# A change to a kernel

A Trainium2 kernel in raw Bass. Each change is traced through the code before it is run; then its result is given, and at the end why.

## The inputs

The reference program's inputs, by name, type and shape:

~~~text
L0_attn_x: float32 [1, 4096, 256]
L0_attn_Wq: float32 [256, 256]
L0_attn_bq: float32 [256]
L0_attn_Wk: float32 [256, 256]
L0_attn_bk: float32 [256]
L0_attn_Wv: float32 [256, 256]
L0_attn_bv: float32 [256]
L0_attn_Wo: float32 [256, 256]
L0_attn_bo: float32 [256]
L0_attn_dp_w1: float32 [256, 128]
L0_attn_dp_b1: float32 [128]
L0_attn_ln_g: float32 [128]
L0_attn_ln_b: float32 [128]
L0_attn_dp_w2: float32 [128, 1]
L0_attn_dp_b2: float32 [1]
L0_attn_g_w1: float32 [1, 16]
L0_attn_g_b1: float32 [16]
L0_attn_g_w2: float32 [16, 1]
L0_attn_g_b2: float32 [1]
L0_ffn_w_shared_in: float32 [256, 512]
L0_ffn_w_shared_out: float32 [256, 256]
L0_ffn_w1_shared: float32 [256, 512]
L0_ffn_w2: float32 [8, 256, 256]
L0_ffn_w_gate: float32 [256, 8]
L0_ffn_gate_bias: float32 [8]
L0_c: float32 [1, 256]
L0_wmod: float32 [256, 1536]
L1_attn_Wq: float32 [256, 256]
L1_attn_Wk: float32 [256, 256]
L1_attn_Wv: float32 [256, 256]
L1_attn_Wb: float32 [256, 4]
L1_attn_Wgamma: float32 [256, 4]
L1_attn_rot_logit: float32 [4]
L1_attn_conv_q: float32 [256, 4]
L1_attn_conv_k: float32 [256, 4]
L1_attn_conv_v: float32 [256, 4]
L1_attn_o_norm_w: float32 [64]
L1_attn_Wo: float32 [256, 256]
L1_attn_frac_conv_w: float32 [4, 256, 2]
L1_attn_frac_gate_w: float32 [256, 1]
L1_attn_frac_gate_b: float32 [1]
L1_attn_mixer_norm_w: float32 [256]
L1_ffn_weight_q: int8 [256, 256]
L1_ffn_weight_scale: float32 [256]
L1_ffn_bias: float32 [256]
L1_c: float32 [1, 256]
L1_wmod: float32 [256, 1536]
~~~

## The kernel

This version passes the check below. Parts that the changes do not touch are left out, as marked.

~~~python
import concourse.bass as bass
from concourse import mybir
from contextlib import ExitStack
F32 = mybir.dt.float32
BF16 = mybir.dt.bfloat16
ACT = mybir.ActivationFunctionType
ALU = mybir.AluOpType
AX = mybir.AxisListType
P = 128
S, E = 4096, 256
T = S // P
G = S // 512
# ... lines 13 to 28 left out
def setup(nc, k, d, sb, sem):
# ... lines 30 to 45 left out
    with ExitStack() as st:
# ... lines 47 to 71 left out
        def _(dve):
# ... lines 73 to 86 left out
            nc.vector.tensor_scalar(k["cb1"][:], rowp[:, 4, 0:E], 1.0, None, ALU.add)
            nc.vector.tensor_copy(k["sb1"][:], rowp[:, 5, 0:E]).then_inc(v_done, 1)
            dve.wait_ge(v_done, 2)
            for l in (0, 1):
                for w in (1, 4):
                    nc.vector.tensor_scalar(k[f"mod{l}"][:, 2 * w:2 * w + 2], k[f"mod{l}"][:, 2 * w:2 * w + 2],
                                            1.0, None, ALU.add)
# ... lines 94 to 96 left out
            nc.vector.tensor_scalar(tmp[:], tmp[:], -1.0, None, ALU.add).then_inc(v_done, 1)
# ... lines 98 to 114 left out
def project(nc, k, d, sem, x_res, v17, HD, qk_dram):
# ... lines 116 to 121 left out
    with ExitStack() as st:
        def sb(n, s, t=F32):
            return st.enter_context(nc.sbuf_tensor(f"project_{n}", s, t))
        def ps(n, s, t=F32):
            return st.enter_context(nc.psum_tensor(f"project_{n}", s, t))
# ... lines 127 to 137 left out
        tp = ps("tp", [P, EH, 512]); qkp = ps("qkp", [P, 2, 512]); vhp = ps("vhp", [P, 4, 512])
# ... lines 139 to 142 left out
        held = sem("aggr_held")
        sheld = sem("project_sp_held")
# ... lines 145 to 147 left out
        def _(sp):
# ... lines 149 to 157 left out
            with sp.Fori(0, G) as g:
                cols = bass.ds(g * 512, 512)
                sp.wait_ge(ad, A(g, "hi_3"))
                sp.sem_inc(sheld, 1)
# ... lines 162 to 170 left out
        def _(act):
# ... lines 172 to 185 left out
            def parts(g, more):
                for m in range(4):
# ... lines 188 to 195 left out
                    nc.scalar.activation(mid[:, m, :], r1[:, m, :], ACT.Copy).then_inc(ad, 1)
# ... lines 197 to 207 left out
        def _(pool):
            nc.gpsimd.memset(eps[:], LN_EPS)
            nc.gpsimd.memset(v17[:, :, :, DH:DH + 1], 1.0).then_inc(pd, 4)
            with pool.Fori(0, G) as g:
                for m in range(4):
                    pool.wait_ge(ad, A(g, f"mid_{m}"))
                    pool.wait_ge(lo_out, 16 * g + 16)
                    nc.gpsimd.tensor_tensor(lo[:, m, :], r1[:, m, :], mid[:, m, :], ALU.subtract).then_inc(pd, 1)
        @block.vector
        def _(dve):
            def normalise(g):
                xt = x_res[:, bass.ds(g * J, J), :]
# ... lines 220 to 224 left out
                dve.sem_inc(held, 1)
# ... lines 226 to 232 left out
                for j in range(J):
                    last = nc.vector.tensor_scalar(xn[:, j, :], xt[:, j, :], mv[:, j, 0:1], rs[:, j:j + 1],
                                                   ALU.subtract, ALU.mult)
                last.then_inc(fvd, 1)
            def rest(g, m):
                dve.wait_ge(ad, A(g, f"hi_{m}"))
                dve.wait_ge(pd, 4 * g + m + 1)
                nc.vector.scalar_tensor_tensor(r1[:, m, :], qkp[:, m % 2, :], bqk[:, m:m + 1], hi[:, m, :],
                                               ALU.add, ALU.subtract).then_inc(vd, 1)
            def values(g):
                for j in range(J):
                    dve.wait_ge(md, M(g, f"vh_{j}"))
                    nc.vector.tensor_copy(v17[:, bass.ds(g * J + j, 1), :, 0:DH],
# ... lines 246 to 249 left out
                dve.sem_inc(held, 1)
# ... lines 251 to 256 left out
                for j in range(J):
                    last = nc.vector.tensor_scalar(HD[:, bass.ds(g * J + j, 1), :],
                                                   vhp[:, j, E:E + HID].rearrange("p (o c) -> p o c", o=1),
                                                   hmv[:, j, 0:1], hrs[:, j:j + 1], ALU.subtract, ALU.mult)
# ... lines 261 to 308 left out
class Gate:
# ... lines 310 to 334 left out
    def on_pool(self, pool):
# ... lines 336 to 338 left out
        def sum_over(a, width, done):
            while width > 1:
                width //= 2
                nc.gpsimd.tensor_tensor(a[:, :, 0:width], a[:, :, 0:width], a[:, :, width:2 * width],
                                        ALU.add).then_inc(pd, 1)
# ... lines 344 to 348 left out
        nc.gpsimd.tensor_tensor(HD[:], HD[:], row(1), ALU.add).then_inc(pd, 1)
# ... lines 350 to 353 left out
        nc.gpsimd.tensor_scalar(HD[:, :, 0:1], HD[:, :, 0:1], self.g2[:, 0:1], None, ALU.add).then_inc(pd, 1)
# ... lines 355 to 357 left out
        nc.gpsimd.tensor_tensor(G1[:], G1[:], wide(1), ALU.add).then_inc(pd, 1)
# ... lines 359 to 367 left out
def attention(nc, k, d, sem, v17, qk_dram, ot_dram, gate=None, later_loads=None, after_max=None):
# ... lines 369 to 405 left out
    with ExitStack() as st:
        def sb(n, s, t=F32):
            return st.enter_context(nc.sbuf_tensor(f"attn_{n}", s, t))
        def ps(n, s, t=F32):
            return st.enter_context(nc.psum_tensor(f"attn_{n}", s, t))
# ... lines 411 to 419 left out
        ES = [ps(f"ES{b}", [P, BLK]) for b in range(2)]
        MS = [ps(f"MS{b}", [P, 512]) for b in range(3)]
        OP = ps("OP", [P, 512])
        held = sem("pool_held")
# ... lines 424 to 429 left out
        sheld = sem("attn_sp_held")
        block = st.enter_context(nc.Block())
        @block.sync
        def _(sp):
# ... lines 434 to 436 left out
            def load(h, b):
                for r in range(6):
                    sp.dma_start(KX[b][DH * r:DH * r + DH, :],
                                 qk_dram[KPARTS[r]][bass.ds(E + h * DH, DH), :]).then_inc(loaded[b], 16)
                    sp.dma_start(QX[b][DH * r:DH * r + DH, :],
                                 qk_dram[QPARTS[r]][bass.ds(h * DH, DH), :]).then_inc(loaded[b], 16)
            def store(h, s, j, c, landed):
                sp.dma_start(ot_dram[bass.ds(h * (DH + 1), DH + 1), 512 * c:512 * c + 512],
                             OS[s][32 * j:32 * j + DH + 1, :]).then_inc(landed, 16)
            def turn(h, b, more):
                for j in reversed(range(TILES)):
                    sp.wait_ge(o_evac, 5 * h + 5 - j)
                    sp.sem_inc(sheld, 1)
                    store(h, 0, j, CH - 1 - j, first_out[j])
                if more:
                    sp.wait_ge(exp_scores, HALVES * h + HALVES)
                    sp.sem_inc(sheld, 1)
                    load(h + NB, b)
                sp.wait_ge(o_evac, 5 * h + 6)
                sp.sem_inc(sheld, 1)
# ... lines 457 to 474 left out
        def _(pool):
            for b in range(NB):
                nc.gpsimd.memset(KX[b][ROWS:MAXR, :], 1.0).then_inc(ready, 1)
            def split_max(h, b, taken):
                pool.wait_ge(pv_done, STEPS * h + STEPS)
                nc.gpsimd.tensor_copy(VH[b][:].rearrange("p t (o c) -> p t o c", o=1),
                                      v17[:, :, bass.ds(h, 1), :]).then_inc(v_copied, 1)
                pool.wait_ge(max_taken, taken)
                pool.sem_inc(held, 1)
                nc.gpsimd.tensor_scalar(parts[:, 0, :], nmT[:], 1.0, None, ALU.mult).then_inc(split, 1)
                pool.wait_ge(split, 4 * h + 5)
                nc.gpsimd.tensor_tensor(rT[:], nmT[:], parts[:, 0, :], ALU.subtract).then_inc(split, 1)
                pool.wait_ge(split, 4 * h + 6)
                pool.sem_inc(held, 1)
                nc.gpsimd.tensor_scalar(parts[:, 1, :], rT[:], 1.0, None, ALU.mult).then_inc(split, 1)
                pool.wait_ge(split, 4 * h + 7)
                nc.gpsimd.tensor_tensor(parts[:, 2, :], rT[:], parts[:, 1, :], ALU.subtract).then_inc(split, 1)
                pool.wait_ge(split, 4 * h + 8)
                pool.sem_inc(held, 1)
# ... lines 494 to 506 left out
        def _(act):
            def take_first(h, j, n):
                act.wait_ge(pv_done, STEPS * h + n + 1 + 3 * STEPS)
                act.wait_ge(first_out[j], 16 * h + 16)
                nc.scalar.activation(OS[0][32 * j:32 * j + 32, :], OP[32 * j:32 * j + 32, :],
                                     ACT.Copy).then_inc(o_evac, 1)
            def take_last(h):
                act.wait_ge(pv_done, STEPS * h + 3 * STEPS)
                act.wait_ge(last_out, 64 * h + 64)
                nc.scalar.activation(OS[1][:], OP[:], ACT.Copy).then_inc(o_evac, 1)
# ... lines 517 to 569 left out
        def _(pe):
            def max_piece(b, slot, n):
                i, c, w = pieces[n]
                diag = c == i // 4
                if diag:
                    for g in range(4):
                        r = slice(32 * g, 32 * g + 32)
                        nc.tensor.matmul(MS[slot][r, w - P + 32 * g:w], k["identb"][:, r], maskb[:, 0, 32 * g:],
                                         start=True, stop=False, skip_group_check=True)
                for g in range(4):
                    r = slice(32 * g, 32 * g + 32)
                    seen = w - 96 + 32 * g if diag else w
                    last = nc.tensor.matmul(MS[slot][r, 0:seen], QX[b][0:ROWS, i * P + 32 * g:i * P + 32 * g + 32],
                                            KX[b][0:ROWS, 512 * c:512 * c + seen], start=not diag, stop=True,
                                            skip_group_check=True)
# ... lines 585 to 595 left out
            def scores(h, b, n, half):
# ... lines 597 to 600 left out
                for _, c, kt, w, o in halves(n, half):
# ... lines 602 to 604 left out
                    if diag:
                        for g in range(4):
                            r = slice(32 * g, 32 * g + 32)
                            nc.tensor.matmul(ES[half][r, o:o + 32 * g + 32], k["identb"][:, r],
                                             maskb[:, 1, 0:32 * g + 32], start=True, stop=False, skip_group_check=True)
                    for g in range(4):
                        r = slice(32 * g, 32 * g + 32)
                        past = 32 * g if diag else 0
                        last = nc.tensor.matmul(ES[half][r, o + past:o + w],
                                                KX[b][0:MAXR, kt * P + 32 * g:kt * P + 32 * g + 32],
                                                QX[b][0:MAXR, a + past:a + w], start=not diag, stop=True,
                                                skip_group_check=True)
                last.then_inc(exp_scores, 1)
            def pv(h, b, n):
# ... lines 619 to 624 left out
                for half in range(2):
                    for j, c, kt, w, o in halves(n, half):
                        last = nc.tensor.matmul(OP[32 * j:32 * j + DH + 1, 512 - w:512], VH[b][:, kt, :],
                                                PT[(2 * n + half) % NPT][:, o:o + w],
                                                start=(kt == 0), stop=(kt == 4 * c + 3), skip_group_check=True)
# ... lines 630 to 671 left out
def layer0_weights(nc, k, d, sb, sem, x_res):
# ... lines 673 to 690 left out
    def scale(dve):
# ... lines 692 to 699 left out
        nc.vector.tensor_tensor(x_res[:], x_res[:], row(bo, T), ALU.add).then_inc(scaled, 1)
    return (wo, w_in, w_so, w2, wg, bg, lower, scaled), issue, scale
def layer0_out(nc, k, d, sem, x_res, ot_dram, inv_dram, weights, later_loads=None):
# ... lines 703 to 710 left out
    with ExitStack() as st:
        def sb(n, s, t=F32):
            return st.enter_context(nc.sbuf_tensor(f"l0out_{n}", s, t))
        def ps(n, s, t=F32):
            return st.enter_context(nc.psum_tensor(f"l0out_{n}", s, t))
# ... lines 716 to 724 left out
        tp = ps("tp", [P, EH, 512]); ring = ps("ring", [P, 4, 512]); shp = ps("shp", [P, 512]); lgp = ps("lgp", [P, 512])
        eps_set = sem("eps_set")
        ol, sums, first_rec = sem("attn_loaded"), sem("sums"), sem("first_reciprocals")
        vd, ad, md, held = sem("p3_dve"), sem("p3_act"), sem("p3_pe"), sem("p3_held")
        fvd, fad, fmd = sem("p3_front_dve"), sem("p3_front_act"), sem("p3_front_pe")
        sheld = sem("l0out_sp_held")
# ... lines 731 to 733 left out
        def _(sp):
            inv_rows = inv_dram.rearrange("(h o) q -> h o q", o=1)
            def load(g, factors):
                cols = bass.ds(g * 512, 512)
                for h in range(EH):
                    hs = slice(8 * h, 8 * h + 8)
# ... lines 740 to 748 left out
            with sp.Fori(1, G) as g:
                sp.wait_ge(fmd, FM(g - 1, "wo"))
                sp.sem_inc(sheld, 1)
# ... lines 752 to 783 left out
        def _(dve):
# ... lines 785 to 794 left out
            def residual(g):
                xt = x_res[:, bass.ds(g * J, J), :]
                dve.wait_ge(fmd, FM(g, "wo"))
                for a in range(2):
                    last = nc.vector.tensor_tensor(xt[:, 2 * a:2 * a + 2, :], xt[:, 2 * a:2 * a + 2, :],
                                                   tp[:, a, :].rearrange("p (j c) -> p j c", j=2), ALU.add)
                last.then_inc(fvd, 1)
                dve.wait_ge(fvd, FV(g, "x1"))
                dve.sem_inc(held, 1)
# ... lines 804 to 807 left out
                dve.sem_inc(held, 1)
# ... lines 809 to 811 left out
            def normalise(g):
                xt = x_res[:, bass.ds(g * J, J), :]
# ... lines 814 to 816 left out
                for j in range(J):
                    last = nc.vector.tensor_scalar(xn[:, j, :], xt[:, j, :], mv[:, j, 0:1], rs[:, j:j + 1],
                                                   ALU.subtract, ALU.mult)
                last.then_inc(fvd, 1)
            def route(g):
                dve.wait_ge(md, M(g, "lg"))
                lg = lgp[:, 0:J * NEXP].rearrange("p (j e) -> p j e", e=NEXP)
                nc.vector.tensor_tensor(lb[:], lg, bg[:].rearrange("p (o e) -> p o e", o=1)
                                        .broadcast_to([P, J, NEXP]), ALU.add).then_inc(vd, 1)
# ... lines 826 to 828 left out
                nc.vector.tensor_tensor(lx[:], lb[:], lm[:].broadcast_to([P, J, NEXP]), ALU.subtract).then_inc(vd, 1)
                dve.wait_ge(ad, A(g, "exp"))
                nc.vector.tensor_reduce(es[:, :, 0], lx[:], AX.X, ALU.add).then_inc(vd, 1)
# ... lines 832 to 844 left out
                nc.vector.tensor_tensor(gt[:], gt[:], eq[:], ALU.add).then_inc(vd, 1)
                dve.wait_ge(vd, V(g, "cnt"))
                nc.vector.tensor_reduce(rank[:], gt[:], AX.X, ALU.add).then_inc(vd, 1)
# ... lines 848 to 853 left out
            def experts(g, j):
                xt = x_res[:, bass.ds(g * J, J), :]
                dve.wait_ge(md, M(g, f"sh_{j}"))
                nc.vector.tensor_tensor(xt[:, j, :], xt[:, j, :], (shp, lgp)[j % 2][:, 0:E],
                                        ALU.add).then_inc(vd, 1)
                for e in range(NEXP):
# ... lines 860 to 862 left out
                    nc.vector.scalar_tensor_tensor(xt[:, j, :], ring[:, e // 2, (e % 2) * E:(e % 2) * E + E],
                                                   w[:, j, e:e + 1], xt[:, j, :], ALU.mult, ALU.add).then_inc(vd, 1)
# ... lines 865 to 959 left out
HB, DK = 4, 64
C = 32
CT = P // C
TAPS = 4
def layer1_weights(nc, d, sb, sem):
    wq = sb("front_wqkv", [P, EH, 3, E], F32); wl9 = sb("front_wl9", [P, EH, 9], F32); b9 = sb("front_b9", [P, 1], F32)
    cw = sb("front_cw", [P, 6, TAPS], F32); fw = sb("front_fw", [P, EH, 4, 2], F32); mw = sb("front_mw", [P, E], F32)
    mix = sb("front_mix", [P, HB], F32); trim = sb("front_trim", [P, C], F32)
# ... lines 968 to 986 left out
def layer1_front(nc, k, d, sem, x_res, gam, kn_dram, vk_dram, a_dram, qk_dram, weights):
# ... lines 988 to 997 left out
    with ExitStack() as st:
        def sb(n, s, t=F32):
            return st.enter_context(nc.sbuf_tensor(f"front_{n}", s, t))
        def ps(n, s, t=F32):
            return st.enter_context(nc.psum_tensor(f"front_{n}", s, t))
# ... lines 1003 to 1010 left out
        X = sb("X", [P, 2, J, HB, DK]); XR = sb("XR", [P, 2, J, HB, DK]);
# ... lines 1012 to 1014 left out
        vk = sb("vk", [P, J, HB, 2 * DK]); AB = sb("AB", [P, J, HB, C])
# ... lines 1016 to 1018 left out
        tp = ps("tp", [P, 512]); mx = ps("mx", [P, 2, 512]); pr = ps("pr", [P, 2, 512]); nat = ps("nat", [P, 512])
        gv = ps("gv", [P, 2, 512])
# ... lines 1021 to 1025 left out
        held, sheld, pheld = sem("p4_held"), sem("p4_sp_held"), sem("p4_pool_held")
        theld, aheld = sem("p4_pe_held"), sem("p4_act_held")
# ... lines 1028 to 1034 left out
        def _(sp):
            for s in xout:
                sp.sem_inc(s, 16 * CT if s is xout[2] else 16)
            def load(g):
                tiles = bass.ds(g * J, J)
                sp.dma_start(cs[:, 0, :, :], cos_v[:, tiles, :]).then_inc(csl, 16)
                sp.dma_start(cs[:, 1, :, :], sin_v[:, tiles, :]).then_inc(csl, 16)
            def store(g):
                tiles = bass.ds(g * J, J)
# ... lines 1044 to 1047 left out
                sp.sem_inc(sheld, 1)
# ... lines 1049 to 1051 left out
                for c in range(CT):
                    sp.dma_start(a_dram[bass.ds(g, 1), c, :, :, :, :].rearrange("o j h i x -> (o i) (j h) x"),
                                 AB[C * c:C * c + C, :, :, :].rearrange("p j h x -> p (j h) x")).then_inc(xout[2], 16)
# ... lines 1055 to 1057 left out
            with sp.Fori(0, G - 1) as g:
                sp.wait_ge(bod, BO(g, "cos2"))
                sp.sem_inc(sheld, 1)
# ... lines 1061 to 1063 left out
            for s in xout:
                sp.wait_ge(s, (16 * G + 16) * (CT if s is xout[2] else 1))
        @block.gpsimd
        def _(pool):
# ... lines 1068 to 1074 left out
            def mixer(g):
                pool.wait_ge(avd, AV(g, "frx"))
                pool.sem_inc(pheld, 1)
                xt = x_res[:, bass.ds(g * J, J), :]
                nc.gpsimd.tensor_tensor(xt, xt, fx[:], ALU.add).then_inc(aod, 1)
            def heads(g):
# ... lines 1081 to 1093 left out
                pool.wait_ge(xout[2], 16 * CT * g + 16 * CT)
# ... lines 1095 to 1097 left out
                nc.gpsimd.tensor_tensor(AB[:], trim[:].rearrange("p (a b c) -> p a b c", a=1, b=1)
                                        .broadcast_to([P, J, HB, C]), bt.broadcast_to([P, J, HB, C]),
# ... lines 1100 to 1104 left out
                nc.gpsimd.tensor_tensor(vk[:, :, :, DK:], XR[:, 1, :, :, :], bt.broadcast_to([P, J, HB, DK]),
# ... lines 1106 to 1111 left out
        def _(act):
# ... lines 1113 to 1119 left out
            def modulate(g, b):
                for h in range(EH):
# ... lines 1122 to 1124 left out
                    nc.scalar.activation(hT[b][:, h, 0:8], hT[1 - b][:, h, 512:520], ACT.Copy)
                    nc.scalar.activation(hT[b][:, h, 8:], tp[:], ACT.Identity,
                                         bias=k["mod1"][:, h:h + 1], scale=k["mod1"][:, 2 + h:3 + h]).then_inc(zad, 1)
            def halo(g):
                act.wait_ge(avd, AV(g - 1, f"cv_5_{TAPS - 2}"))
                nc.scalar.activation(pre[:, :, 0:3], pre[:, :, 512:515], ACT.Copy).then_inc(aad, 1)
            def take_projection(g, m):
# ... lines 1132 to 1134 left out
                nc.scalar.activation(acc[:, 0, m, :], pr[:, m % 2, :], ACT.Copy, scale=cw[:, m, TAPS - 1:TAPS])
                nc.scalar.activation(pre[:, m, 3:], pr[:, m % 2, :], ACT.Copy).then_inc(aad, 1)
# ... lines 1137 to 1140 left out
            def rates(g):
# ... lines 1142 to 1145 left out
                act.sem_inc(aheld, 1)
                nc.scalar.activation(lg[:, :, 0:8], logits[:, :, 0:8], ACT.Sigmoid)
                nc.scalar.activation(lg[:, :, 8:9], logits[:, :, 8:9], ACT.Sigmoid, bias=b9[:])
                nc.scalar.activation(gam[:, bass.ds(g * J, J), :], logits[:, :, 4:8], ACT.Sigmoid).then_inc(aad, 1)
# ... lines 1150 to 1158 left out
            def take_heads(g, j):
                act.wait_ge(bmd, BM(g, f"nat_{j}"))
                nc.scalar.activation(X[:, :, j, :, :].rearrange("p a h c -> p a (h c)"),
                                     nat[:].rearrange("p (a n) -> p a n", a=2), ACT.Copy).then_inc(bad, 1)
            def own_share(g):
# ... lines 1164 to 1167 left out
                for h in range(HB):
                    last = nc.scalar.activation(XR[:, :, :, h, :], X[:, :, :, h, :], ACT.Copy, scale=omx[:, h:h + 1])
# ... lines 1170 to 1177 left out
            def take_turned(g, j):
                act.wait_ge(bmd, BM(g, f"qkT_{j}"))
                act.wait_ge(xout[3], 16 * g + 16)
                nc.scalar.activation(qkG[:, j, :], pr[:, j % 2, :], ACT.Copy).then_inc(bad, 1)
# ... lines 1182 to 1227 left out
        def _(dve):
            dve.wait_ge(mixed, 1)
            dve.wait_ge(wl, NWL)
            nc.vector.tensor_scalar(omx[:], mix[:], -1.0, 1.0, ALU.mult, ALU.add)
            nc.vector.tensor_tensor(mw[:], mw[:], k["ga1"][:], ALU.mult)
            nc.vector.tensor_reduce(f1[:], fw[:, :, :, 1], AX.X, ALU.add).then_inc(sw2, 1)
            dve.wait_ge(sw2, 1)
            nc.vector.tensor_scalar(f1[:], f1[:], 2.0, None, ALU.add).then_inc(coef, 1)
# ... lines 1236 to 1241 left out
            def statistics(g):
                xt = x_res[:, bass.ds(g * J, J), :]
# ... lines 1244 to 1247 left out
                dve.sem_inc(held, 1)
# ... lines 1249 to 1251 left out
            def normalise(g):
                xt = x_res[:, bass.ds(g * J, J), :]
# ... lines 1254 to 1256 left out
                for j in range(J):
                    last = nc.vector.tensor_scalar(xn[:, j, :], xt[:, j, :], mv[:, j, 0:1], rs[:, j:j + 1],
                                                   ALU.subtract, ALU.mult)
                last.then_inc(zvd, 1)
            def convolve(g, a, taps=range(TAPS - 1)):
                for t in taps:
                    for m in (a, a + 1):
# ... lines 1264 to 1267 left out
                        nc.vector.scalar_tensor_tensor(acc[:, (t + 1) % 2, m, :], pre[:, m, t:t + 512],
                                                       cw[:, m, t:t + 1], acc[:, t % 2, m, :],
                                                       ALU.mult, ALU.add).then_inc(avd, 1)
# ... lines 1271 to 1281 left out
            def take_values(g, j):
# ... lines 1283 to 1286 left out
                nc.vector.tensor_tensor(vk[:, j, :, 0:DK], vals[:, j % 2, :].rearrange("p (h c) -> p h c", h=HB),
                                        bt4[:, j, :].rearrange("p (h o) -> p h o", o=1)
                                        .broadcast_to([P, HB, DK]), ALU.mult).then_inc(bvd, 1)
            def rotate(g):
# ... lines 1291 to 1294 left out
                for half, part, slots in ((0, te, slice(0, 2)), (1, to, slice(1, 3))):
# ... lines 1296 to 1301 left out
                nc.vector.tensor_tensor(ev[:, :, 0, :], ev[:, :, 0, :], od[:, :, 0, :], ALU.subtract).then_inc(bvd, 1)
                nc.vector.tensor_tensor(ev[:, :, 1, :], ev[:, :, 1, :], od[:, :, 1, :], ALU.add).then_inc(bvd, 1)
                dve.wait_ge(bvd, BV(g, "rb"))
                dve.wait_ge(bad, BA(g, "own"))
                nc.vector.tensor_tensor(XR[:].rearrange("p a j h c -> p (a j h c)"),
                                        XR[:].rearrange("p a j h c -> p (a j h c)"),
                                        te[:].rearrange("p a n i c -> p (a n i c)"), ALU.add).then_inc(bvd, 1)
            def square_sums(g):
                dve.wait_ge(bad, BA(g, "sq"))
                nc.vector.tensor_reduce(ss[:].rearrange("p a j h -> p (a j h)"),
                                        te[:].rearrange("p a n i c -> p (a n) (i c)"), AX.X, ALU.add).then_inc(bvd, 1)
            def norms(g):
# ... lines 1314 to 1318 left out
                nc.vector.tensor_tensor(xf, xf, rr[:].rearrange("p a j h o -> p (a j h) o")
                                        .broadcast_to([P, J * 2 * HB, DK]), ALU.mult).then_inc(bvd, 1)
            def mask_products(g):
# ... lines 1322 to 1324 left out
                nc.vector.tensor_tensor(by_bank(AB), gp[:, :, 0:J * DK].rearrange("p b (n c) -> p b n c", c=C),
# ... lines 1326 to 1366 left out
        def _(pe):
# ... lines 1368 to 1431 left out
            def square(g, j):
# ... lines 1433 to 1435 left out
                pe.sem_inc(theld, 1)
                for c in range(CT):
                    for h in range(HB):
                        r = slice(DK * (h % 2), DK * (h % 2) + DK)
                        a = (h // 2) * 2 * P + C * c
                        o = j * DK + (h // 2) * C
                        kT = qkG[r, j, a:a + C]
                        last = nc.tensor.matmul(gp[C * c:C * c + C, h % 2, o:o + C], kT, kT, start=True, stop=True)
# ... lines 1444 to 1466 left out
            with pe.Fori(1, G // 2 - 1) as i:
                for b in range(2):
                    turn(2 * i + b, b, True, True, True)
            for n in range(G - 2, G):
                turn(n, n % 2, True, True, True)
            turn(G, 0, False, True, True)
            turn(G + 1, 1, False, False, True)
def delta_rule(nc, k, d, sem, gam, o_all, kn_dram, vk_dram, qk_dram, a_dram, tt_dram):
    DF = Steps("atm", "QE", "MT", back=2)
    DT = Steps("S_0", "S_1", "S_2", "S_3", back=2)
    AF_ = Steps("UW", "UBD", "B", back=2)
    AT = Steps("O", back=2)
    MF = Steps("at", "uw", "qe", "mt", "b", back=2)
    MT_ = Steps("ob", "rec_0", "rec_1", "rec_2", "rec_3", "o", back=2)
    LA, LT = 7, 4
    HEAD = 4
    WB = 8
    def column_blocks(i):
        return [(c, min(c + WB, i)) for c in range(0, i, WB)]
    before = [sum(len(column_blocks(r)) for r in range(1, i)) for i in range(C + 1)]
    with ExitStack() as st:
        def sb(n, s, t=F32):
            return st.enter_context(nc.sbuf_tensor(f"delta_{n}", s, t))
        def ps(n, s, t=F32):
            return st.enter_context(nc.psum_tensor(f"delta_{n}", s, t))
        AF = sb("AF", [P, HB, C, C]); TT = sb("TT", [P, HB, C, C]); tmp = sb("tmp", [P, HB, C - 1, C - 1])
        KN = [sb(f"KN{b}", [P, HB, DK]) for b in range(2)]
        KBD = [sb(f"KBD{b}", [P, HB, CT, DK]) for b in range(2)]
        VK = [sb(f"VK{b}", [P, HB, 2 * DK]) for b in range(2)]
        QK = [sb(f"QK{b}", [P, 2, 2, P]) for b in range(2)]
        TTb = [sb(f"TTb{b}", [P, HB, P]) for b in range(2)]
        UW = [sb(f"UW{b}", [P, HB, 2 * DK]) for b in range(2)]
# ... lines 1499 to 1512 stand in the diff
        head_out, rest_out = sem("tt_head_out"), sem("tt_rest_out")
        loaded = [sem(f"tile_loaded{b}") for b in range(2)]
# ... lines 1515 to 1521 stand in the diff
            rows_of = lambda a: a.rearrange("p h c i -> p (h c i)")
            tt_rows = tt_dram.rearrange("t (c h) x -> (t c) (h x)", c=CT)
            for c in range(CT):
                sp.dma_start(rows_of(AF[c::CT, :, :, :]), a_dram[:, c, :, :, :, :].rearrange("g j h i x -> g j (h i x)"))\
                    .then_inc(al, 16)
            sp.dma_start(causal[:], d["c_causal"]).then_inc(wl, 16)
            sp.dma_start(id64[:], d["c_id64"]).then_inc(wl, 16)
            sp.dma_start(chunk[:], d["c_chunk"]).then_inc(wl, 16)
            sp.wait_ge(cleared, 1)
            def load(t, b):
                one = bass.ds(t, 1)
                q = loaded[b]
                sp.dma_start(KN[b][:].rearrange("p h c -> p (h c)"), kn_dram[:, one, :]).then_inc(q, 16)
                sp.dma_start(VK[b][:].rearrange("p h c -> p (h c)"), vk_dram[:, one, :]).then_inc(q, 16)
                sp.dma_start(QK[b][:].rearrange("p a b c -> p (a b c)"), qk_dram[:, one, :]).then_inc(q, 16)
                for c in range(CT):
                    r = slice(C * c, C * c + C)
                    sp.dma_start(KBD[b][r, :, c, :], kn_dram[r, one, :].rearrange("p o (h c) -> p (o h) c", h=HB))\
                        .then_inc(q, 16)
            def load_inverse(t, b):
                one = bass.ds(t, 1)
                for c in range(CT):
                    r = slice(C * c, C * c + C)
                    sp.dma_start(TTb[b][r, :, r], tt_dram[one, HB * c:HB * c + HB, :]
                                 .rearrange("o h (x i) -> x (o h) i", i=C)).then_inc(t_loaded[b], 16)
            load(0, 0)
            load(1, 1)
            sp.wait_ge(row, C - 1)
            sp.dma_start(tt_rows[0:HEAD * CT, :], rows_of(TT[0:HEAD * CT, :, :, :])).then_inc(head_out, 16)
            sp.dma_start(tt_rows[HEAD * CT:, :], rows_of(TT[HEAD * CT:, :, :, :])).then_inc(rest_out, 16)
            sp.wait_ge(head_out, 16)
            load_inverse(0, 0)
            load_inverse(1, 1)
            sp.wait_ge(rest_out, 16)
            with sp.Fori(0, T // 2 - 1) as i:
                for b in range(2):
                    t = 2 * i + b
                    sp.wait_ge(mf, MF(t, "b"))
                    sp.wait_ge(df, DF(t, "QE"))
                    sp.sem_inc(sheld, 1)
                    load_inverse(t + 2, b)
                    load(t + 2, b)
        @block.gpsimd
        def _(pool):
            nc.gpsimd.memset(TT[:], 0.0).then_inc(unit, 1)
# ... lines 1567 to 1573 stand in the diff
            def gi_of(t, b):
                pool.wait_ge(df, DF(t - 2, "MT"))
                pool.sem_inc(held, 1)
                gv = gall[:, bass.ds(t * CT * 2, CT * 2)].rearrange("p (c a o) -> p a c o", c=CT, o=1)
                nc.gpsimd.tensor_tensor(gI[b][:], id64[:].rearrange("p (a b c) -> p a b c", a=1, b=1)
                                        .broadcast_to([P, 2, CT, DK]), gv.broadcast_to([P, 2, CT, DK]),
                                        ALU.mult).then_inc(gi, 1)
            with pool.Fori(0, T // 2) as i:
                for b in range(2):
                    gi_of(2 * i + b, b)
        @block.scalar
        def _(act):
            act.wait_ge(cleared, 1)
            act.sem_inc(af, AF_.primed)
            act.sem_inc(at_, AT.primed)
            def front_uw(t, b):
                act.wait_ge(mf, MF(t, "uw"))
                act.wait_ge(mt_, MT_(t - 2, "ob"))
                nc.scalar.activation(UW[b][:].rearrange("p h c -> p (h c)"), uwp[:], ACT.Copy).then_inc(af, 1)
                for c in range(CT):
                    r = slice(C * c, C * c + C)
                    last = nc.scalar.activation(UBD[b][r, :, c, :],
                                                uwp[r, :].rearrange("p (h c) -> p h c", h=HB)[:, :, 0:DK], ACT.Copy)
                last.then_inc(af, 1)
# ... lines 1598 to 1613 stand in the diff
                front_b(t, b)
            front_uw(0, 0)
            front_b(0, 0)
            with act.Fori(0, T // 2 - 1) as i:
                for b in (1, 0):
                    both(2 * i + 2 - b, b)
            both(T - 1, 1)
            tail(T - 1, 1)
        @block.vector
        def _(dve):
            dve.wait_ge(wl, 48)
            for par in range(2):
                nc.vector.tensor_tensor(GM[:, :, par, :, :].rearrange("p t c a -> p t c a"),
                                        gam[:, :, par::2].rearrange("p t (o a) -> p t o a", o=1)
                                        .broadcast_to([P, T, CT, 2]),
                                        chunk[:].rearrange("p (o c q) -> p o c q", o=1, q=1)
                                        .broadcast_to([P, T, CT, 2]), ALU.mult).then_inc(gm_done, 1)
            dve.wait_ge(gm_mm, 1)
            nc.vector.tensor_copy(gall[:], rp[:, 0:T * CT * 2]).then_inc(gm_cp, 1)
            dve.wait_ge(unit, 2)
            dve.wait_ge(al, 16 * CT)
            for i in range(1, C):
                if i >= 2:
                    dve.wait_ge(row, i - 1)
                for a, b in column_blocks(i):
                    nc.vector.tensor_tensor(tmp[:, :, a:b, a:i], AF[:, :, i:i + 1, a:i].broadcast_to([P, J, b - a, i - a]),
                                            TT[:, :, a:b, a:i], ALU.mult).then_inc(prod, 1)
                for n, (a, b) in enumerate(column_blocks(i)):
                    dve.wait_ge(prod, before[i] + n + 1)
                    last = nc.vector.tensor_reduce(TT[:, :, a:b, i], tmp[:, :, a:b, a:i], AX.X, ALU.add)
                last.then_inc(row, 1)
            dve.wait_ge(cleared, 1)
            dve.sem_inc(df, DF.primed)
            dve.sem_inc(dt_, DT.primed)
            def f_at(t, b):
                dve.wait_ge(mf, MF(t, "at"))
                dve.wait_ge(mt_, MT_(t - 2, "ob"))
                nc.vector.tensor_tensor(atm[b][:].rearrange("p (a b) c -> p b a c", b=2),
                                        atp[:, :, 0:2 * P].rearrange("p b (a c) -> p b a c", a=2),
                                        causal[:].rearrange("p (a b c) -> p a b c", a=1, b=1)
                                        .broadcast_to([P, 2, 2, P]), ALU.mult).then_inc(df, 1)
            def f_qe(t, b):
                dve.wait_ge(mf, MF(t, "qe"))
                dve.wait_ge(mt_, MT_(t - 2, "o"))
                nc.vector.tensor_tensor(QE[b][:], QK[b][:, :, 1, :], qep[:, 0:2 * P]
                                        .rearrange("p (a c) -> p a c", a=2), ALU.subtract).then_inc(df, 1)
            def f_mt(t, b):
# ... lines 1661 to 1678 stand in the diff
                t_s(t - 1, 1 - b, 1)
                f_qe(t, b)
                t_s(t - 1, 1 - b, 2)
                f_mt(t, b)
                t_s(t - 1, 1 - b, 3)
            f_at(0, 0)
            f_qe(0, 0)
            f_mt(0, 0)
            with dve.Fori(0, T // 2 - 1) as i:
                for b in (1, 0):
                    both(2 * i + 2 - b, b)
            both(T - 1, 1)
            for c in range(CT):
                t_s(T - 1, 1, c)
        @block.tensor
        def _(pe):
            pe.wait_ge(gm_done, 2)
            for par in range(2):
                last = nc.tensor.matmul(rp[DK * par:DK * par + DK, 0:T * CT * 2], k["ones"][:, 0:DK],
                                        GM[:, :, par, :, :], start=True, stop=True)
            last.then_inc(gm_mm, 1)
            pe.wait_ge(gm_cp, 1)
            pe.wait_ge(cleared, 1)
            pe.sem_inc(mf, MF.primed)
# ... lines 1703 to 1709 stand in the diff
                                            QK[b][r, h // 2, 1, :], start=True, stop=True)
                last.then_inc(mf, 1)
            def f_uw(t, b, turn):
                pe.wait_ge(t_loaded[b], 16 * LT * (turn + 1))
                pe.wait_ge(af, AF_(t - 1, "UBD"))
                for h in range(HB):
                    last = nc.tensor.matmul(uwp[:, h * P:(h + 1) * P], TTb[b][:, h, :], VK[b][:, h, :],
                                            start=True, stop=True)
                last.then_inc(mf, 1)
            def f_qe(t, b):
                pe.wait_ge(af, AF_(t, "UW"))
                pe.wait_ge(df, DF(t, "atm"))
                for h in range(HB):
                    r = slice(DK * (h % 2), DK * (h % 2) + DK)
                    last = nc.tensor.matmul(qep[r, (h // 2) * P:(h // 2) * P + P], UW[b][:, h, DK:], atm[b][:, h, :],
                                            start=True, stop=True)
                last.then_inc(mf, 1)
            def f_mt(t, b):
                pe.wait_ge(df, DF(t - 1, "MT"))
                for h in range(HB):
                    r = slice(DK * (h % 2), DK * (h % 2) + DK)
                    o = (h // 2) * 2 * P
                    last = nc.tensor.matmul(mtp[r, o:o + 2 * P], UW[b][:, h, DK:], KBD[b][:, h, :, :],
                                            start=True, stop=True)
                last.then_inc(mf, 1)
            def f_b(t, b):
                pe.wait_ge(af, AF_(t, "UBD"))
                for h in range(HB):
                    r = slice(DK * (h % 2), DK * (h % 2) + DK)
                    o = (h // 2) * 2 * P
                    last = nc.tensor.matmul(bp[r, o:o + 2 * P], KN[b][:, h, :], UBD[b][:, h, :, :],
                                            start=True, stop=True)
                last.then_inc(mf, 1)
# ... lines 1743 to 1762 stand in the diff
                f_at(t, b, turn)
                t_ob(t - 1, 1 - b)
                t_rec(t - 1, 1 - b, 0)
                f_uw(t, b, turn)
                t_rec(t - 1, 1 - b, 1)
                f_qe(t, b)
                t_rec(t - 1, 1 - b, 2)
                f_mt(t, b)
                t_rec(t - 1, 1 - b, 3)
                f_b(t, b)
            f_at(0, 0, 0)
            f_uw(0, 0, 0)
            f_qe(0, 0)
            f_mt(0, 0)
            f_b(0, 0)
            with pe.Fori(0, T // 2 - 1) as i:
                both(2 * i + 1, 1, i)
                both(2 * i + 2, 0, i + 1)
            both(T - 1, 1, T // 2 - 1)
            t_ob(T - 1, 1)
            for c in range(CT):
                t_rec(T - 1, 1, c)
MAGIC = 1.5 * 2.0 ** 23
def layer1_back(nc, k, d, sem, x_res, o_all, out):
    V1, A1, M1 = Steps("ss", "rr", "on", "x3"), Steps("sq", "ostd", "oT"), Steps("otp", "wo")
    V2, A2, O2 = Steps("stats", "aggr", "rstd", "xn"), Steps("std"), Steps("hm", "ha")
    V3, M3, O3 = Steps("amax", "xs", "ri", "qr", "q", "qT", "y", "out"), Steps("qtp", "lin"), Steps("x3b")
    with ExitStack() as st:
        def sb(n, s, t=F32):
            return st.enter_context(nc.sbuf_tensor(f"back_{n}", s, t))
        def ps(n, s, t=F32):
            return st.enter_context(nc.psum_tensor(f"back_{n}", s, t))
        wo = sb("wo1", [P, EH, E]); w8 = sb("w8", [P, EH, E // 4], mybir.dt.int32); wq = sb("wq8", [P, EH, E], BF16)
# ... lines 1796 to 1804 left out
        otp = ps("otp", [P, EH, 512]); wop = ps("wop", [P, 2, 512]); qtp = ps("qtp", [P, EH, 512], BF16)
        lin = ps("lin", [P, 2, 512])
# ... lines 1807 to 1810 left out
        held, held2, sheld, aheld = (sem(f"p6_{n}_held") for n in ("dve", "pool", "sp", "act"))
# ... lines 1812 to 1815 left out
        def _(sp):
            sp.dma_start(wo[:], d["L1_attn_Wo"].rearrange("(h p) n -> p h n", p=P)).then_inc(wl, 16)
            sp.dma_start(w8[:], d["L1_ffn_weight_q"].rearrange("(h p) n -> p h n", p=P)).then_inc(wl, 16)
            for h in range(2):
                sp.dma_start(onw[DK * h:DK * h + DK, :], d["L1_attn_o_norm_w"].rearrange("(c o) -> c o", o=1))\
# ... lines 1821 to 1824 left out
            with sp.Fori(0, G) as g:
                sp.wait_ge(v3, V3(g, "out"))
                sp.sem_inc(sheld, 1)
                sp.dma_start(out_v[:, bass.ds(g * J, J), :], y[:]).then_inc(out_sent, 16)
            sp.wait_ge(out_sent, 16 * G + 16)
        @block.gpsimd
        def _(pool):
# ... lines 1832 to 1834 left out
            def modulate(g):
# ... lines 1836 to 1838 left out
                nc.gpsimd.tensor_tensor(h4[:], h4[:], row(k["sb1"]), ALU.add).then_inc(o2, 1)
            def residual_and_bias(g):
                pool.wait_ge(v3, V3(g - 1, "out"))
                pool.sem_inc(held2, 1)
                nc.gpsimd.tensor_tensor(x3b[:], x_res[:, bass.ds(g * J, J), :], row(bi), ALU.add).then_inc(o3, 1)
# ... lines 1844 to 1857 left out
        def _(act):
            act.wait_ge(wl, 16 * 6)
            act.wait_ge(eps_set, 1)
            def squares(g):
                act.wait_ge(v1, V1(g - 1, "ss"))
                act.sem_inc(aheld, 1)
                nc.scalar.activation(SQ[:], o_all[:, bass.ds(g * J, J), :], ACT.Square).then_inc(a1, 1)
            def head_spread(g):
                act.wait_ge(v1, V1(g, "ss"))
                nc.scalar.activation(osd[:], ss[:], ACT.Sqrt, bias=eps[:], scale=1.0 / DK).then_inc(a1, 1)
            def take_turned(g):
                act.wait_ge(m1, M1(g, "otp"))
                nc.scalar.activation(oT[:], otp[:], ACT.Copy, scale=onw[:]).then_inc(a1, 1)
# ... lines 1871 to 1890 left out
        def _(dve):
# ... lines 1892 to 1900 left out
            def head_sums(g):
                dve.wait_ge(a1, A1(g, "sq"))
                nc.vector.tensor_reduce(ss[:], SQ[:].rearrange("p j (h c) -> p (j h) c", c=DK), AX.X,
                                        ALU.add).then_inc(v1, 1)
            def head_norms(g):
                ot = o_all[:, bass.ds(g * J, J), :]
# ... lines 1907 to 1909 left out
                nc.vector.tensor_tensor(on[:].rearrange("p j (h c) -> p (j h) c", c=DK),
                                        ot.rearrange("p j (h c) -> p (j h) c", c=DK),
                                        rr[:].broadcast_to([P, J * HB, DK]), ALU.mult).then_inc(v1, 1)
            def residual(g):
                xt = x_res[:, bass.ds(g * J, J), :]
                dve.wait_ge(m1, M1(g, "wo"))
                for a in range(2):
                    last = nc.vector.tensor_tensor(xt[:, 2 * a:2 * a + 2, :], xt[:, 2 * a:2 * a + 2, :],
                                                   wop[:, a, :].rearrange("p (j c) -> p j c", j=2), ALU.add)
                last.then_inc(v1, 1)
            def statistics(g):
                xt = x_res[:, bass.ds(g * J, J), :]
                dve.wait_ge(v1, V1(g, "x3"))
                dve.sem_inc(held, 1)
# ... lines 1924 to 1927 left out
                dve.sem_inc(held, 1)
# ... lines 1929 to 1931 left out
            def normalise(g):
                xt = x_res[:, bass.ds(g * J, J), :]
# ... lines 1934 to 1936 left out
                for j in range(J):
                    last = nc.vector.tensor_scalar(xn[:, j, :], xt[:, j, :], mv[:, j, 0:1], rs[:, j:j + 1],
                                                   ALU.subtract, ALU.mult)
# ... lines 1940 to 1947 left out
            def quantise(g):
                dve.wait_ge(v3, V3(g, "ri"))
                for j in range(J):
                    last = nc.vector.tensor_scalar(q32[:, j, :], h4[:, j, :], ri[:, j:j + 1], MAGIC,
                                                   ALU.mult, ALU.add)
                last.then_inc(v3, 1)
                dve.wait_ge(v3, V3(g, "qr"))
                nc.vector.tensor_scalar(qb[:], q32[:], -MAGIC, 127.0, ALU.add, ALU.min).then_inc(v3, 1)
# ... lines 1956 to 1958 left out
            def output(g):
# ... lines 1960 to 1967 left out
                nc.vector.tensor_tensor(y[:], y[:], x3b[:], ALU.add).then_inc(v3, 1)
# ... lines 1969 to 2050 left out
def build(nc, d, out):
# ... lines 2052 to 2057 left out
    am = nc.dram_tensor("a_blocks", [G, CT, J, HB, C, C], F32, kind="Internal").ap()
    tt = nc.dram_tensor("t_blocks", [T, CT * HB, C * C], F32, kind="Internal").ap()
    with ExitStack() as st:
        def sb(n, s, t):
            return st.enter_context(nc.sbuf_tensor(n, s, t))
        def sem(n):
            return st.enter_context(nc.semaphore(n))
# ... lines 2065 to 2084 left out
        o_all = sb("o_all", [P, T, E], F32)
        delta_rule(nc, k, d, sem, gam, o_all, kn, vk, qk, am, tt)
        layer1_back(nc, k, d, sem, x_res, o_all, out)
def constants():
# ... lines 2089 to 2091 left out
    inv = (np.float32(1.0) / np.float32(10000.0) ** (np.arange(0, DK, 2, dtype=np.float32) / np.float32(DK)))
    ang = np.arange(S, dtype=np.float32)[:, None] * inv.astype(np.float32)[None, :]
    same = i[:, None] // C == i[None, :] // C
    return {
# ... lines 2096 to 2100 left out
        "c_trim": -(i[:, None] % C > np.arange(C)[None, :]).astype(np.float32),
        "c_causal": (same & (i[:, None] <= i[None, :])).astype(np.float32),
        "c_id64": (i[:, None] % DK == np.arange(DK)[None, :]).astype(np.float32),
        "c_chunk": (i[:, None] // C == np.arange(CT)[None, :]).astype(np.float32) / C,
# ... lines 2105 to 2123 left out
~~~

## The check

Each version is built for the chip and then run in the instruction-level simulator with its race detector on. The run must end, and the outputs must be finite and agree with the reference within bounds. A version can fail by a data race, a semaphore race, a deadlock, NaN or inf, wrong values, a read of memory that it has not written, or a refusal by the build. The simulator fills memory that was never written with NaN and refuses most reads of bytes that still belong to an earlier tile.

## Change 1, to the kernel above

~~~diff
--- before.py
+++ after.py
@@ -1499,14 +1499,15 @@
         UBD = [sb(f"UBD{b}", [P, HB, CT, DK]) for b in range(2)]
         atm = [sb(f"atm{b}", [P, HB, P]) for b in range(2)]
         QE = [sb(f"QE{b}", [P, 2, P]) for b in range(2)]
-        MTb = [sb(f"MTb{b}", [P, 2, CT, P]) for b in range(2)]
-        BB = [sb(f"BB{b}", [P, 2, CT, P]) for b in range(2)]
+        MTb = [sb(f"MTb{b}", [P, 2, CT, DK]) for b in range(2)]
+        BB = [sb(f"BB{b}", [P, 2, CT, DK]) for b in range(2)]
         gI = [sb(f"gI{b}", [P, 2, CT, DK]) for b in range(2)]
-        SB = sb("SB", [P, CT, 2, P])
+        SB = sb("SB", [P, CT, 2, DK])
         GM = sb("GM", [P, T, 2, CT, 2]); gall = sb("gall", [P, T * CT * 2])
         causal = sb("causal", [P, P]); id64 = sb("id64", [P, DK]); chunk = sb("chunk", [P, CT])
-        atp = ps("atp", [P, 2, 512]); uwp = ps("uwp", [P, 512]); qep = ps("qep", [P, 512])
-        mtp = ps("mtp", [P, 512]); bp = ps("bp", [P, 512]); op = ps("op", [P, 512]); rp = ps("rp", [P, 512])
+        atp = ps("atp", [P, 2, 512]); uwp = ps("uwp", [P, 512]); mtp = ps("mtp", [P, 512])
+        bp = ps("bp", [P, 512]); op = ps("op", [P, 2, 512]); rp = ps("rp", [P, 512])
+        qep = atp[:, 0, 2 * P:]
         wl, gm_done, gm_mm, gm_cp = sem("w5_loaded"), sem("gm_done"), sem("gm_mm"), sem("gm_copied")
         cleared = sem("delta_cleared")
         al, unit, prod, row = sem("a_loaded"), sem("unit_set"), sem("products"), sem("rows_done")
@@ -1515,7 +1516,7 @@
         t_loaded = [sem(f"tt_loaded{b}") for b in range(2)]
         df, dt_, af, at_, mf, mt_, gi = (sem(n) for n in ("dve_front", "dve_tail", "act_front", "act_tail",
                                                           "pe_front", "pe_tail", "gI_done"))
-        held, sheld, aheld = sem("p5_pool_held"), sem("p5_sp_held"), sem("p5_act_held")
+        held, sheld, aheld, theld = (sem(f"p5_{n}_held") for n in ("pool", "sp", "act", "pe"))
         block = st.enter_context(nc.Block())
         @block.sync
         def _(sp):
@@ -1567,7 +1568,7 @@
             pool.wait_ge(unit, 1)
             nc.gpsimd.memset(TT[:].rearrange("p t c i -> p t (c i)")[:, :, 0:C * C:C + 1], 1.0).then_inc(unit, 1)
             for b in range(2):
-                for buf in (KBD, TTb, UBD, MTb, BB):
+                for buf in (KBD, TTb, UBD):
                     nc.gpsimd.memset(buf[b][:], 0.0)
             nc.gpsimd.memset(SB[:], 0.0).then_inc(cleared, 1)
             pool.wait_ge(gm_cp, 1)
@@ -1598,16 +1599,12 @@
             def front_b(t, b):
                 act.wait_ge(mf, MF(t, "b"))
                 act.wait_ge(dt_, DT(t - 2, "S_3"))
-                for q in range(2):
-                    r = slice(DK * q, DK * q + DK)
-                    last = nc.scalar.activation(BB[b][r, :, :, r],
-                                                bp[r, :].rearrange("p (a c x) -> p a c x", a=2, c=CT), ACT.Copy)
-                last.then_inc(af, 1)
+                nc.scalar.activation(BB[b][:].rearrange("p a c x -> p (a c x)"), bp[:], ACT.Copy).then_inc(af, 1)
             def tail(t, b):
                 act.wait_ge(mt_, MT_(t, "o"))
                 act.sem_inc(aheld, 1)
-                nc.scalar.activation(o_all[:, bass.ds(t, 1), :].rearrange("p o c -> p (o c)"), op[:, 0:E],
-                                     ACT.Copy).then_inc(at_, 1)
+                nc.scalar.activation(o_all[:, bass.ds(t, 1), :].rearrange("p o (a q x) -> p (o q) a x", a=2, q=2),
+                                     op[:, :, 0:P].rearrange("p q (a x) -> p q a x", a=2), ACT.Copy).then_inc(at_, 1)
             def both(t, b):
                 front_uw(t, b)
                 tail(t - 1, 1 - b)
@@ -1661,18 +1658,14 @@
                 dve.wait_ge(mf, MF(t, "mt"))
                 dve.wait_ge(mt_, MT_(t - 2, "rec_3"))
                 dve.wait_ge(gi, t + 1)
-                for q in range(2):
-                    r = slice(DK * q, DK * q + DK)
-                    last = nc.vector.tensor_tensor(MTb[b][r, :, :, r], gI[b][r, :, :, :],
-                                                   mtp[r, :].rearrange("p (a c x) -> p a c x", a=2, c=CT),
-                                                   ALU.subtract)
-                last.then_inc(df, 1)
+                nc.vector.tensor_tensor(MTb[b][:], gI[b][:], mtp[:].rearrange("p (a c x) -> p a c x", a=2, c=CT),
+                                        ALU.subtract).then_inc(df, 1)
             def t_s(t, b, c):
                 dve.wait_ge(mt_, MT_(t, f"rec_{c}"))
                 if c == 0:
                     dve.wait_ge(af, AF_(t, "B"))
                 nc.vector.tensor_tensor(SB[:, (c + 1) % CT, :, :], BB[b][:, :, c, :],
-                                        rp[:, 0:2 * P].rearrange("p (a c) -> p a c", a=2), ALU.add).then_inc(dt_, 1)
+                                        rp[:, 0:P].rearrange("p (a c) -> p a c", a=2), ALU.add).then_inc(dt_, 1)
             def both(t, b):
                 f_at(t, b)
                 t_s(t - 1, 1 - b, 0)
@@ -1703,7 +1696,7 @@
             pe.sem_inc(mt_, MT_.primed)
             def f_at(t, b, turn):
                 pe.wait_ge(loaded[b], 16 * LA * (turn + 1))
-                pe.wait_ge(df, DF(t - 1, "atm"))
+                pe.wait_ge(df, DF(t - 1, "QE"))
                 for h in range(HB):
                     r = slice(DK * (h % 2), DK * (h % 2) + DK)
                     last = nc.tensor.matmul(atp[:, h % 2, (h // 2) * P:(h // 2) * P + P], QK[b][r, h // 2, 0, :],
@@ -1743,20 +1736,26 @@
             def t_ob(t, b):
                 pe.wait_ge(at_, AT(t - 1, "O"))
                 for h in range(HB):
-                    last = nc.tensor.matmul(op[:, h * DK:(h + 1) * DK], atm[b][:, h, :], UW[b][:, h, 0:DK],
-                                            start=(h == 0), stop=False, skip_group_check=True)
+                    last = nc.tensor.matmul(op[:, h % 2, (h // 2) * DK:(h // 2) * DK + DK], atm[b][:, h, :],
+                                            UW[b][:, h, 0:DK], start=(h < 2), stop=False, skip_group_check=True)
                 last.then_inc(mt_, 1)
             def t_rec(t, b, c):
                 pe.wait_ge(dt_, DT(t, f"S_{c - 1}") if c else DT(t - 1, "S_3"))
                 if c == 0:
                     pe.wait_ge(df, DF(t, "MT"))
+                pe.sem_inc(theld, 1)
                 for a in range(2):
-                    last = nc.tensor.matmul(rp[:, a * P:(a + 1) * P], MTb[b][:, a, c, :], SB[:, c, a, :],
-                                            start=True, stop=True)
+                    for q in range(2):
+                        r = slice(DK * q, DK * q + DK)
+                        last = nc.tensor.matmul(rp[r, a * DK:(a + 1) * DK], MTb[b][r, a, c, :], SB[r, c, a, :],
+                                                start=True, stop=True)
                 last.then_inc(mt_, 1)
                 for a in range(2):
-                    last = nc.tensor.matmul(op[C * c:C * c + C, a * P:(a + 1) * P], QE[b][:, a, C * c:C * c + C],
-                                            SB[:, c, a, :], start=False, stop=True, skip_group_check=True)
+                    for q in range(2):
+                        r = slice(DK * q, DK * q + DK)
+                        last = nc.tensor.matmul(op[C * c:C * c + C, q, a * DK:(a + 1) * DK],
+                                                QE[b][r, a, C * c:C * c + C], SB[r, c, a, :],
+                                                start=False, stop=True, skip_group_check=True)
                 if c == CT - 1:
                     last.then_inc(mt_, 1)
             def both(t, b, turn):
~~~

### Trace

1. The diff in order.
- MTb, BB and SB shrink from a last dimension of P to DK.
- PSUM: `op` grows to `[P, 2, 512]`, the separate `qep` goes, and `qep = atp[:, 0, 2 * P:]`.
- Semaphores: `theld` is new.
- Pool: the memsets of MTb and BB go.
- ACT: `front_b` becomes one copy; `tail` reads two banks of `op` and permutes heads.
- DVE: `f_mt` becomes one instruction; `t_s` reads `rp[:, 0:P]`.
- PE: `f_at` waits for `DF(t - 1, "QE")` instead of "atm"; `t_ob` spreads heads over two banks with `start=(h < 2)`; `t_rec` gets `theld` and K=64 matmuls per q.

2. PSUM space. atp 2, uwp 1, mtp 1, bp 1, op 2, rp 1 make 8 banks of 8. The old set was 2+1+1+1+1+1+1 = 8. SBUF only shrinks.

3. The shared bank. Do `qep` and `atp` overlap in bytes? `f_at` writes columns `(h // 2) * P` to +P, thus 0:256 of banks 0 and 1. `qep` covers 256:512 of bank 0, and `f_qe` writes `qep[r, 0:128]` and `[r, 128:256]`. The bytes are disjoint, so the matter is the bank. PE `f_qe(t)` waits `DF(t, "atm")`, so DVE has finished reading atp of t. PE `f_at(t+1)` waits `DF(t, "QE")`, so DVE has finished reading qep. Between `f_qe(t)` and `f_at(t+1)` PE writes rp, op, mtp and bp only. The start=True in `f_qe` clears bits of bank 0, but atp(t) is already consumed and no group there is open. No bank collision remains.

4. Does the later wait close a cycle? For t=1, PE waits `DF(0, "QE")`, produced by the DVE prologue `f_qe(0, 0)` after PE `f_qe(0, 0)`. For t=2, DVE reaches `f_qe(1)` after `t_s(0,0)` and `t_s(0,1)`, which need rec_0, rec_1 and AF "B" of tile 0. PE issues all of `both(1)`, including rec_0 to rec_3 and `f_qe(1)`, before `f_at(2)`. For t=31 the pattern is the same. At t=0 the target is `DF(-1, "QE")`; the body of Steps is left out, but back=2 and `DF.primed` cover two earlier trips, and -1 is one of them. The other waits inside `both` are unchanged. No cycle appears.

5. The products of `t_rec`. Head h = 2a+q sits on partitions 64q to 64q+63. `f_mt` writes `mtp[r, o:o+2P]` with o = a*256, moving KBD as (c, x), so mtp is (a, c, x) on rows r, which is the new view in `f_mt`. MTb, gI and that view are all [128, 2, 4, 64]. The old blocks off the diagonal were zero, so contracting only over r with `MTb[b][r, a, c, :]` and `SB[r, c, a, :]` gives the same numbers. Output `rp[r, a*64:(a+1)*64]` for four (a, q) pairs fills 128 partitions by 128 columns, exactly what `t_s` reads as [P, 2, 64].

6. The values into SB. BB comes whole from `bp[:]`: 512 columns equal 2*4*64, written by `f_b` for h = 0..3 at rows r and o = 0 or 256. BB and MTb are fully written before use, so the removed memsets leave no unwritten byte. SB is still memset whole, and PE waits `cleared` before `rec_0` of tile 0 reads `SB[:, 0]`. Each of these buffers keeps its wait against overwrite: MTb waits `MT_(t - 2, "rec_3")`, BB waits `DT(t - 2, "S_3")`.

7. Accumulation in `op`. `t_ob` h=0 starts bank 0 columns 0:64, and h=1 starts bank 1 columns 0:64. Does h=2 at bank 0 columns 64:128 with start=False pick up old sums? The Trainium skill on PSUM says first_mm clears bits of the whole bank in the written quadrants and a later matmul overwrites where the bit is clear; M=128 covers all four quadrants. So h=2 and h=3 overwrite. Later `t_rec` writes at partitions 32c, columns a*64 of bank q, find set bits and add. No start=True falls in these two banks until the next `t_ob`, which waits `AT(t - 1, "O")`.

8. Row tiles. q=0 contracts partitions 0-63, q=1 contracts 64-127. In `op` they land in different banks. In `rp` they share one bank: q=0 writes partitions 0-63, q=1 writes 64-127. Is that a collision? The Trainium skill's PSUM page records the measured fault for different row tiles in one bank x quadrant, though it also quotes a vendor sentence that says bank without the quadrant. Here quadrants 0,1 and 2,3 are disjoint. The measured rule is not met; the broader sentence leaves a residue of risk. Operand starts 0 and 64 with outputs at 0, 64 or 32c are aligned tile positions, with both SBUF operands on the same partitions.

9. rp against DVE. `t_rec` c writes rp after `S_{c-1}` (or `S_3` of t-1), so `t_s` has read it. The increment for rec_c sits on the last rp matmul (q=1); matmuls complete in program order by the TensorE page. DVE then reads rp while PE works on op, a different bank. `t_s` writes `SB[(c+1)%4]` while PE reads `SB[c]`, distinct slots; the last reader of the written slot is an earlier PE matmul, already complete.

10. `tail`. `op[:, q, a*64+x]` is head 2a+q, and o_all is split as (a q x), so the permutation matches. Can "(o q)" group dimensions whose strides do not nest? o has size 1. `load_inverse` groups `(o h)` over a four-row slice of a sixteen-row dimension, where strides do not nest either, so size 1 is accepted by the builder. Both sides are [128, 2, 2, 64]. ACT waits MT_ "o", incremented on the last op matmul of c=3, which follows the bank 0 one in order.

11. `theld` receives 4 increments per tile, 128 in all, and nothing waits on it. The tuple unpacks four names in the order pool, sp, act, pe. `qep[:, 0:2 * P]` on a view still gives [P, 256].

12. Weighing. No certain fault emerged. The riskiest new access is the pair of row tiles writing rp in one bank, closed by `rp[r, ...]` keeping each q in its own quadrants; next is qep in atp's bank, closed by `pe.wait_ge(df, DF(t - 1, "QE"))`. The forecast is that the version passes.

Verdict before the run: it passes the check (chance of passing: 86 in 100).

### Result

The version passed the check. It also gave the right result on a Trainium2 chip.

## Why change 1 passed

A near version failed with a data race:

~~~text
PsumBankConflict: PSUM bank conflict (core 0): PE WRITE(delta_qr) and the earlier DVE READ(delta_qr) both use PSUM bank 3, partitions 0-31, and nothing orders them: the earlier instruction is DVE instruction #3780 and engine PE is only synchronized with DVE instructions through #3779.
Prior Instruction I-22951 : DVE TensorTensor wait:S[pe_tail]>=R[DVE_tmp_22948] out=[dt.float32@delta_SB_set+256:[[512, 128], [1, 128]]] in=[dt.float32@delta_BB0_set+64:[[512, 128], [256, 2], [1, 64]], dt.float32@delta_qr_set+256:[[512, 128], [1, 128]]] op=AluOpType.add  update:S[dve_tail]++1
[cut]
~~~

From that version to this one:

~~~diff
--- before.py
+++ after.py
@@ -1506,7 +1506,7 @@
         GM = sb("GM", [P, T, 2, CT, 2]); gall = sb("gall", [P, T * CT * 2])
         causal = sb("causal", [P, P]); id64 = sb("id64", [P, DK]); chunk = sb("chunk", [P, CT])
-        atp = ps("atp", [P, 2, 512]); uwp = ps("uwp", [P, 512]); qr = ps("qr", [P, 2, E])
-        mtp = ps("mtp", [P, 512]); bp = ps("bp", [P, 512]); op = ps("op", [P, 2, 512])
-        qep, rp = qr[:, 0, :], qr[:, 1, :]
+        atp = ps("atp", [P, 2, 512]); uwp = ps("uwp", [P, 512]); mtp = ps("mtp", [P, 512])
+        bp = ps("bp", [P, 512]); op = ps("op", [P, 2, 512]); rp = ps("rp", [P, 512])
+        qep = atp[:, 0, 2 * P:]
         wl, gm_done, gm_mm, gm_cp = sem("w5_loaded"), sem("gm_done"), sem("gm_mm"), sem("gm_copied")
         cleared = sem("delta_cleared")
@@ -1697,5 +1697,5 @@
             def f_at(t, b, turn):
                 pe.wait_ge(loaded[b], 16 * LA * (turn + 1))
-                pe.wait_ge(df, DF(t - 1, "atm"))
+                pe.wait_ge(df, DF(t - 1, "QE"))
                 for h in range(HB):
                     r = slice(DK * (h % 2), DK * (h % 2) + DK)
~~~

The place most easily broken is `qep = atp[:, 0, 2 * P:]`, because `qep` now shares a bank with scores that DVE also reads. The bytes are disjoint (columns 0:256 and 256:512), but the PSUM skill page has two engines collide per bank and quadrant, whatever the bytes.

Both directions are ordered. `f_qe(t)` waits `DF(t, "atm")`, so the DVE read of `atp` is over. `f_at(t + 1)` waits `DF(t, "QE")`, so the DVE read of `qep` is over.

In the near version `qr` is `[P, 2, E]`, 2048 bytes, one bank for `qep` and `rp`. The DVE read in the message has `delta_qr_set+256` and `delta_BB0_set+64` as inputs and writes `delta_SB_set+256`: it is `t_s` with c = 1. On PE `f_qe` follows `t_rec` c = 1 and waits only for "UW" and "atm", neither of which covers that `t_s`. The PE write is therefore likely `f_qe`; the message does not name it. Here `rp` has its own bank, and its next writer waits `S_{c-1}`.

The new "QE" wait is the price of moving `qep` into the bank of `atp`. A version with the move and the old "atm" wait was not run.

The trace in hindsight. Step 3 decided it, with step 9 for `rp`: together they order every DVE read of the two banks before the next PE write. The recounts agree: 8 banks before and after, 512 columns into BB, 128 increments of `theld`. Step 4 rested on the left-out body of `Steps` for `DF(-1, "QE")`, and step 10 partly on what the builder accepts for "(o q)". The pass settles both for this code. The right result on the chip also answers the doubt in step 8 for these shapes: K=64 row tiles writing disjoint quadrants of the `rp` bank did no visible harm.

To carry over. When PSUM tensors are repacked so that two share a bank, list every access of the other engines to that bank and check each against the new neighbour's accesses by any different engine, reads included, in the pipelined order, even where the columns are disjoint.
